# A change to a kernel

A Trainium2 kernel in raw Bass. Each change is traced through the code before it is run; then its result is given, and at the end why.

## The inputs

From the reference program:

~~~python
kernel_name = 'mk_seq_postln_d1_jaxref_r8_12b81b'
~~~

The reference program's inputs, by name, type and shape:

~~~text
L0_attn_x: float32 [16, 512, 128]
L0_attn_W1_q: float32 [64, 256]
L0_attn_W2_q: float32 [64, 256]
L0_attn_W1_k: float32 [64, 128]
L0_attn_W2_k: float32 [64, 128]
L0_attn_Wv: float32 [128, 128]
L0_attn_bv: float32 [128]
L0_attn_Wo: float32 [128, 128]
L0_attn_bo: float32 [128]
L0_ffn_Wg_s: float32 [256, 128]
L0_ffn_Wu_s: float32 [256, 128]
L0_ffn_Wd_s: float32 [128, 256]
L0_ffn_Wg: float32 [8, 256, 128]
L0_ffn_Wu: float32 [8, 256, 128]
L0_ffn_Wd: float32 [8, 128, 256]
L0_ffn_Wr: float32 [8, 128]
L0_ffn_rb: float32 [8]
~~~

## The kernel

This version passes the check below. Parts that the changes do not touch are left out, as marked.

~~~python
import concourse.bass as bass
from concourse import mybir
from contextlib import ExitStack
FP32 = mybir.dt.float32
FP16 = mybir.dt.float16
I32 = mybir.dt.int32
ALU = mybir.AluOpType
ACT = mybir.ActivationFunctionType
AX = mybir.AxisListType
P = 128
T = 512
NT = T // P
H = 16
DH = P // H
HP = H // 4
# ... lines 16 to 20 left out
NE = 8
# ... lines 22 to 28 left out
NCHUNK = 5
# ... lines 30 to 48 left out
def block_program(nc, x, W1_q, W2_q, W1_k, W2_k, Wv, bv, Wo, bo, Wg_s, Wu_s, Wd_s, Wg, Wu, Wd, Wr, rb, out):
    NB = x.shape[0]
    ctx = ExitStack()
    with ctx:
# ... lines 53 to 85 left out
        qkT = sb1("qkT", [P, 2, HP, 2, T], FP16)
        probs = sb1("probs", [P, 2, NCHUNK, CHUNK])
        oT_raw = sb1("oT_raw", [P, HP, T])
# ... lines 89 to 131 left out
        proj_full = sem("proj_full"); proj_read = sem("proj_read")
        prodB_done = sem("prodB_done"); prodB_read = sem("prodB_read")
        feat_done = sem("feat_done"); featT_full = sem("featT_full"); featT_read = sem("featT_read")
        s_full = sem("s_full"); s_exp = sem("s_exp"); masked = sem("masked"); pv_done = sem("pv_done")
        o_read = sem("o_read")
        outT_full = sem("outT_full"); outT_read = sem("outT_read")
# ... lines 138 to 144 left out
        logit_full = sem("logit_full"); logit_read = sem("logit_read"); tanh_done = sem("tanh_done")
        picks_done = sem("picks_done"); rank_full = sem("rank_full"); rank_read = sem("rank_read")
        rows_ready = sem("rows_ready"); rows_out = [sem("rows_out0"), sem("rows_out1")]; mate_done = sem("mate_done"); bv_spread = sem("bv_spread")
        loads = [
            (w_nat[0:64, 0, :], W1_q[:, 0:P]), (w_nat[64:128, 0, :], W1_k),
            (w_nat[0:64, 1, :], W2_q[:, 0:P]), (w_nat[64:128, 1, :], W2_k),
            (w_nat[:, 2, :], Wv), (w_nat[0:64, 3, :], W1_q[:, P:2 * P]), (w_nat[64:128, 3, :], W2_q[:, P:2 * P]),
            (w_nat[:, 4, :], Wo),
            (bv_col[:, :], bv.rearrange("(p o) -> p o", o=1)),
            (bo_bc[:, :], bo.partition_broadcast(P)), (wr_raw[:, :], Wr), (rb_bc[:, :], rb.partition_broadcast(P)),
        ]
        CONSTS = 11 + NE
        PEEL = 4
        def over_batches(eng, body):
            body(0, 0, True, False)
            for b in range(1, PEEL):
                body(b, b % 2, False, False)
            with eng.Fori(PEEL // 2, NB // 2 - 1) as i:
                body(2 * i, 0, False, False)
                body(2 * i + 1, 1, False, False)
            body(NB - 2, 0, False, False)
# ... lines 166 to 171 stand in the diff
            q_one, k_one = (p12[:, one, s].rearrange("p t h c -> p (t h) c") for s in range(2))
            for i, l0, n in ((0, 0, 3), (1, 3, 2), (2, 5, 1)):
                yield d[:, 0, :, l0:l0 + n], q_many[:, :, i + 1:4], spread(q_one[:, :, i:i + 1], 2, n)
            for j, l0, n in ((1, 0, 1), (2, 1, 2), (3, 3, 3)):
                yield d[:, 1, :, l0:l0 + n], spread(k_many[:, :, j:j + 1], 2, n), k_one[:, :, 0:n]
        block_scope = ExitStack()
        block = block_scope.enter_context(nc.Block())
        @block.sync
        def _(sp):
            for dst, src in loads:
                sp.dma_start(dst, src).then_inc(wts_in, 16)
            for par in range(2):
                sp.sem_inc(x1_out[par], 16)
                sp.sem_inc(x1T_out[par], 16)
            def body(b, par, first, last):
                if routes(b):
                    store_x1(b - 2, par)
# ... lines 189 to 206 left out
        def _(pool):
# ... lines 208 to 241 left out
            def dispatch(c, par, tiles):
                if tiles[0] == 0:
                    pool.wait_ge(rows_ready, c + 1)
                    pool.sem_inc(parted, 1)
                for t in tiles:
                    for k in range(2):
                        pool.indirect_dma_start(
                            out=rows_dram, in_=xrow[:, par, t, k, :], in_offset=None,
                            out_offset=bass.IndirectOffsetOnAxis(ap=slot_i[:, par, k, t:t + 1], axis=0),
                            bounds_check=TAIL - 1, oob_is_err=False).then_inc(rows_out[par], 16)
            def line_products(c):
                pool.wait_ge(proj_read, NT * (c + 1))
                pool.wait_ge(prodB_read, c)
                for dst, many, one in products(prodB, 0, 1):
                    pool.tensor_tensor(dst, many, one, ALU.mult).then_inc(prodB_done, 1)
            def inv_std(c):
                pool.wait_ge(var_done, c + 1)
                pool.tensor_tensor(rstd[:, :], vareps[:, :], minus_half[:, :], ALU.pow).then_inc(rstd_done, 1)
            def mask(b, g, chunks=range(NCHUNK)):
                for c in chunks:
                    pool.wait_ge(s_exp, NCHUNK * HP * b + NCHUNK * g + c + 1)
                    pool.sem_inc(parted, 1)
                    for col, n, step in SQUARES[c]:
                        v = probs[:, g % 2, c, col:col + (n - 1) * step + P] if step == P or n == 1 else None
                        if v is None:
                            v = probs[:, g % 2, c, col:col + n * step].rearrange("p (n k) -> p n k", n=n)[:, :, 0:P]
                        else:
                            v = v.rearrange("p (n k) -> p n k", n=n)
                        pool.affine_select(out=v, in_=v, compare_op=ALU.is_ge, fill=0.0, base=0,
# ... lines 271 to 297 stand in the diff
            dispatch(NB - 1, 1, range(NT))
            for par in range(2):
                pool.wait_ge(rows_out[par], 2 * NT * 16 * NB // 2 + 16)
        NMASK = sum(len(v) for v in SQUARES.values())
        NPROD = 6
        @block.tensor
        def _(pe):
            pe.wait_ge(consts, CONSTS)
            pe.wait_ge(wts_in, 16 * len(loads))
            for j in range(5):
                if j >= 2:
                    pe.wait_ge(wT_read, j - 1)
                pe.transpose(W[j % 2][:, 0:P], w_nat[:, j, :], ident[:, :]).then_inc(wT_full, 1)
            def transpose_x(c, par):
                pe.wait_ge(xin_in[par], 16 * (c // 2 + 1) if isinstance(c, int) else 16 * ((c - par) // 2 + 1))
                for t in range(NT):
                    mm = pe.transpose(W0[:, t * P:(t + 1) * P], x_in[:, par, t, :], ident[:, :])
                mm.then_inc(xT_full, 1)
            def project(c, t):
                w = W[(t + 1) % 2]
                if t == 0:
                    pe.wait_ge(xT_read, c + 1)
                if t >= 2:
                    pe.wait_ge(proj_read, NT * c + t - 1)
                pe.matmul(w[:, 0:3 * P], xT[:, 1 + t * P:1 + (t + 1) * P], w_allT[:, :], start=True, stop=False,
                          skip_group_check=True)
                pe.matmul(w[:, 0:2 * P].rearrange("p (a n) -> p a n", a=2)[:, :, 0:H * 4], xT[:, t * P:(t + 1) * P],
                          w_prevT[:, :].rearrange("p (a n) -> p a n", a=2), start=False, stop=True,
                          skip_group_check=True)\
                    .then_inc(proj_full, 1)
            def transpose_feat(c, g):
# ... lines 329 to 335 stand in the diff
                        first = s * NT * H + t * H + 4 * g
                        mm = pe.transpose(w[:, s, t * P:(t + 1) * P],
                                          feat[:, first:first + 4, :].rearrange("p h f -> p (h f)"), ident16[:, :])
                mm.then_inc(featT_full, 1)
            MATES = len(BANK_MATE)
            mates = [0]
            def scores(b, par, g, chunks):
                if chunks[0] == 0:
                    mates[0] = 0
                for c in chunks:
                    n = NCHUNK * HP * b + NCHUNK * g + c
                    if not (isinstance(n, int) and n < 2):
                        pe.wait_ge(s_exp, n - 1)
                    if c == 0:
                        pe.wait_ge(featT_read, HP * b + g + 1)
                    for (j, kb), (cc, col) in PIECES.items():
                        if cc == c:
                            q = qkT[32 * j:32 * j + 32, par, g, 0, kb * P:T]
                            k = qkT[32 * j:32 * j + 32, par, g, 1, kb * P:(kb + 1) * P]
                            if (j, kb) in BANK_MATE:
                                mates[0] += 1
                                pe.wait_ge(mate_done, MATES * (HP * b + g) + mates[0])
                            mm = pe.matmul(S[(g + c) % 2][:, col:col + T - kb * P], k, q, start=True, stop=True)
                            if (j, kb) in BANK_MATE.values():
                                mm.then_inc(mate_done, 1)
                    mm.then_inc(s_full, 1)
            def weigh(b, par, g, blocks):
                n = HP * b + g
                if blocks[0] == 0:
                    pe.wait_ge(masked, NMASK * (n + 1))
                    if not (isinstance(n, int) and n < 2):
                        pe.wait_ge(o_read, n - 1)
                for kb in blocks:
                    for j in range(4):
                        c, col = PIECES[(j, kb)]
                        mm = pe.matmul(O[g % 2][32 * j:32 * j + 32, kb * P:T], v_aug[:, par, kb, 4 * g + j, :],
                                       probs[:, g % 2, c, col:col + T - kb * P], start=(kb == 0), stop=(kb == NT - 1),
                                       skip_group_check=True)
                if blocks[-1] == NT - 1:
# ... lines 375 to 387 stand in the diff
                    mm = pe.transpose(W[(t + 1) % 2][:, g * P:(g + 1) * P], oT_raw[:, g, t * P:(t + 1) * P], ident[:, :])
                mm.then_inc(outT_full, 1)
            def transpose_o(c):
                pe.wait_ge(outT_read, NT * (c + 1))
                for t in range(NT):
                    mm = pe.transpose(W0[:, t * P:(t + 1) * P], o_tok[:, t, :], ident[:, :])
                mm.then_inc(oT_full, 1)
            def project_out(c):
                pe.wait_ge(oT_read, c + 1)
                for t in range(NT):
                    mm = pe.matmul(W0[:, t * P:(t + 1) * P], oT[:, t * P:(t + 1) * P], w_oT[:, :], start=True, stop=True)
                mm.then_inc(y_full, 1)
            pe.wait_ge(wT_read, 5)
            pe.wait_ge(bv_spread, 1)
            pe.matmul(W1[:, 0:P], bv_cols[:, :], w_oT[:, :], start=True, stop=True).then_inc(wT_full, 1)
            pe.transpose(W0[:, 0:NE], wr_raw[:, :], ident[0:NE, 0:NE]).then_inc(wT_full, 1)
            pe.wait_ge(wT_read, 7)
            transpose_x(0, 0)
            for t in range(NT):
                project(0, t)
# ... lines 408 to 417 stand in the diff
                for s in range(2):
                    for t in range(NT):
                        mm = pe.transpose(w[:, s, t * P:(t + 1) * P], halves[:, t, s * P:(s + 1) * P], ident16[:, :])
                mm.then_inc(x1T_full, 1)
            def router(c, par):
                pe.wait_ge(x1T_read, c + 1)
                for t in range(NT):
                    for n, (a, w) in enumerate(((0, 0), (0, 1), (1, 0))):
                        mm = pe.matmul(W1[:, t * NE:(t + 1) * NE], x1T[:, par, a, t * P:(t + 1) * P], wr_T[:, w, :],
                                       start=(n == 0), stop=(n == 2))
# ... lines 428 to 433 stand in the diff
                    n = NT - t
                    src = spread(picks[:, t:t + 1, :], 1, n)
                    mm = pe.matmul(W1[:, (t + 1) * NE:(NT + 1) * NE].rearrange("p (n e) -> p n e", n=n), ones16[:, :],
                                   src, start=False, stop=(t == NT - 1), skip_group_check=True)
                mm.then_inc(rank_full, 1)
            def body(b, par, first, last):
# ... lines 440 to 525 stand in the diff
                act.wait_ge(proj_full, NT * c + t + 1)
                if t == 0:
                    act.wait_ge(prodB_done, NPROD * c)
                    act.wait_ge(prodB_read, c)
                    if not (isinstance(c, int) and c < 2):
                        act.wait_ge(pv_done, HP * (c - 1))
                act.copy(p12[:, :, :, t].rearrange("p a s h c -> p (a s) (h c)"),
                         W[(t + 1) % 2][:, 0:2 * P].rearrange("p (a n) -> p a n", a=4))
                act.copy(v_aug[:, par, t, :, 0:DH], W[(t + 1) % 2][:, 2 * P:3 * P].rearrange("p (h d) -> p h d", d=DH))\
                    .then_inc(proj_read, 1)
            def exps(b, g, chunks):
                for c in chunks:
                    n = HP * b + g
                    act.wait_ge(s_full, NCHUNK * n + c + 1)
                    if c == 0 and not (isinstance(n, int) and n < 2):
                        act.wait_ge(pv_done, n - 1)
                    act.activation(probs[:, g % 2, c, :], S[(g + c) % 2][:, :], ACT.Exp,
                                   scale=-SCALE / SPLIT_UP ** 2).then_inc(s_exp, 1)
            def copy_out(b, g):
                act.wait_ge(pv_done, HP * b + g + 1)
                if g == 0:
                    act.wait_ge(outT_full, NT * b)
                act.copy(oT_raw[:, g, :], O[g % 2][:, :]).then_inc(o_read, 1)
            def copy_oT(c):
                act.wait_ge(oT_full, c + 1)
                act.copy(oT[:, :], W0[:, :]).then_inc(oT_read, 1)
            def copy_x1T(c, par):
                act.wait_ge(x1T_full, c + 1)
                act.wait_ge(x1T_out[par], 16 * ((c - par) // 2) + 16)
                act.copy(x1T[:, par].rearrange("p s n -> p (s n)"), W1[:, :].bitcast(FP16)).then_inc(x1T_read, 1)
            def tanh_logits(c):
                act.wait_ge(logit_read, c + 1)
                act.activation(rt["prob"][:, :, :], rt["logit"][:, :, :], ACT.Tanh, scale=0.5).then_inc(tanh_done, 1)
            def load_x(c, par):
                act.wait_ge(xres_done, c - 1) if not (isinstance(c, int) and c < 2) else None
                act.dma_start(x_in[:, par], x[bass.ds(c, 1)].rearrange("a (t p) d -> p (a t) d", p=P))\
                    .then_inc(xin_in[par], 16)
            load_x(0, 0)
            load_x(1, 1)
# ... lines 565 to 609 stand in the diff
            def chain(ins):
                ins.then_inc(dve_step, 1)
                count[0] += 1
                dve.wait_ge(dve_step, base[0] + count[0])
            dve.wait_ge(consts, CONSTS)
            for j in range(5):
                dve.wait_ge(wT_full, j + 1)
                src = W[j % 2][:, 0:P]
                if j == 2:
                    ins = dve.tensor_copy(w_allT[:, 2 * P:3 * P], src)
                elif j == 4:
                    ins = dve.tensor_copy(w_oT[:, :], src)
                else:
                    src = src.rearrange("p (s h c) -> p s h c", s=2, c=4)
                    dst = (w_allT[:, j * P:(j + 1) * P] if j < 2 else w_prevT[:, :])\
                        .rearrange("p (s h c) -> p s h c", s=2, c=4)
                    for c in range(4):
# ... lines 627 to 633 left out
            dve.wait_ge(wT_full, 6)
            dve.tensor_tensor(bo_bc[:, :], W1[:, 0:P], bo_bc[:, :], ALU.add).then_inc(wT_read, 1)
            dve.wait_ge(wT_full, 7)
            dve.tensor_scalar(wr_T[:, 0, :], W0[:, 0:NE], UP, None, ALU.mult).then_inc(rank_read, 1)
            dve.wait_ge(rank_read, 1)
            dve.scalar_tensor_tensor(out=wr_T[:, 1, :], in0=W0[:, 0:NE], scalar=UP, in1=wr_T[:, 0, :], op0=ALU.mult,
                                     op1=ALU.subtract).then_inc(wT_read, 1)
            dve.tensor_copy(iota_e[:, :, :], iota_i[:, :, :])
            dve.tensor_copy(rb4[:, :, :], spread(rb_bc[:, :].rearrange("p (o e) -> p o e", o=1), 1, NT))
            dve.wait_ge(wT_read, 7)
            def copy_xT(c):
                dve.wait_ge(xT_full, c + 1)
                dve.wait_ge(proj_full, NT * c)
                dve.tensor_copy(xT[:, 1:T + 1], W0[:, :]).then_inc(xT_read, 1)
            def lines_a(c):
                dve.wait_ge(proj_read, NT * (c + 1))
# ... lines 650 to 655 stand in the diff
                chain(ins)
                chain(dve.tensor_reduce(nrm[:, :], prodB[:, :, :], AX.X, ALU.add))
            def lines_b(c):
                chain(dve.tensor_scalar(nrm[:, :], nrm[:, :], 1e-24, None, ALU.max))
                dve.tensor_scalar(nhalf[:, :], nrm[:, :], -0.5, None, ALU.mult)
                chain(dve.tensor_scalar(rs_b[:, :].bitcast(I32), nrm[:, :].bitcast(I32), 1, None,
                                        ALU.logical_shift_right))
                chain(dve.tensor_scalar(rs_a[:, :].bitcast(I32), rs_b[:, :].bitcast(I32), -1.0, float(0x5f3759df),
                                        ALU.mult, ALU.add))
                for _ in range(3):
                    chain(dve.tensor_tensor(rs_b[:, :], rs_a[:, :], rs_a[:, :], ALU.mult))
                    chain(dve.tensor_tensor(rs_b[:, :], rs_b[:, :], nhalf[:, :], ALU.mult))
                    chain(dve.scalar_tensor_tensor(out=rs_a[:, :], in0=rs_b[:, :], scalar=1.5, in1=rs_a[:, :],
                                                   op0=ALU.add, op1=ALU.mult))
            def lines_c(c):
                rs = spread(rs_a[:, :].rearrange("p (h o) -> p h o", o=1), 2, LINE)
                chain(dve.scalar_tensor_tensor(out=prodB[:, :, :], in0=prodA[:, :, :], scalar=SPLIT_UP, in1=rs,
                                               op0=ALU.mult, op1=ALU.mult))
                dve.wait_ge(featT_full, HP * c)
# ... lines 675 to 682 left out
            def copy_feat(c, par, g):
                dve.wait_ge(featT_full, HP * c + g + 1)
                dve.tensor_copy(qkT[:, par, g, :, :].rearrange("p s n -> p (s n)"),
                                W[(g + 1) % 2][:, :].bitcast(FP16)).then_inc(featT_read, 1)
            def normalise(c, t):
# ... lines 688 to 690 left out
                dve.tensor_tensor(o_tok[:, t, :].rearrange("p (h d) -> p h d", d=DH), w[:, :, 0:DH],
                                  spread(rden[:, t, :].rearrange("p (h o) -> p h o", o=1), 2, DH), ALU.mult)\
                    .then_inc(outT_read, 1)
# ... lines 694 to 707 left out
            def norm_out(c, par):
                dve.wait_ge(rstd_done, c + 1)
                dve.wait_ge(x1_out[par], 16 * ((c - par) // 2) + 16)
                for t in range(NT):
                    ins = dve.tensor_scalar(x1[:, par, t, :], ysum[:, t, :], meanvar[:, t, 0:1], rstd[:, t:t + 1],
                                            ALU.subtract, ALU.mult)
                ins.then_inc(x1_done, 1)
            def split(c, par):
                dve.wait_ge(x1_done, c + 1)
                dve.wait_ge(rows_out[par], 2 * NT * 16 * ((c - par) // 2) + 16)
                h = xrow[:, par, :, 0, 0:P].bitcast(FP16)
                chain(dve.tensor_scalar(h[:, :, 0:P], x1[:, par, :, :], UP, None, ALU.mult))
                chain(dve.scalar_tensor_tensor(out=h[:, :, P:2 * P], in0=x1[:, par, :, :], scalar=UP,
                                               in1=h[:, :, 0:P], op0=ALU.mult, op1=ALU.subtract))
                dve.tensor_copy(xrow[:, par, :, 1, 0:P], xrow[:, par, :, 0, 0:P]).then_inc(split_done, 1)
            def read_logits(c):
                dve.wait_ge(logit_full, c + 1)
                dve.scalar_tensor_tensor(out=rt["logit"][:, :, :], in0=W1[:, 0:NT * NE].rearrange("p (t e) -> p t e", t=NT),
                                         scalar=1.0 / UP ** 2, in1=rb4[:, :, :], op0=ALU.mult, op1=ALU.add)\
                    .then_inc(logit_read, 1)
            def choose(c, par):
# ... lines 729 to 747 left out
            def slots(c, par):
                dve.wait_ge(rank_full, c + 1)
                slot = rt["slot"][:, :, :]
                chain(dve.tensor_tensor(slot, W1[:, 0:NT * NE].rearrange("p (t e) -> p t e", t=NT),
                                        spread(next_slot[:, :].rearrange("p (o e) -> p o e", o=1), 1, NT), ALU.add))
                dve.tensor_tensor(next_slot[:, :], next_slot[:, :], W1[:, NT * NE:(NT + 1) * NE], ALU.add)\
                    .then_inc(rank_read, 1)
                for k in range(2):
                    ins = dve.tensor_tensor(oneslot[:, k], one[:, k], slot, ALU.mult)
                chain(ins)
                chain(dve.tensor_reduce(slot_f[:, :, :], oneslot[:, :, :, :], AX.X, ALU.add))
                dve.tensor_copy(slot_i[:, par], slot_f[:, :, :]).then_inc(rows_ready, 1)
            def add_bias(c, par):
                dve.wait_ge(xT_full, c + 1)
                dve.tensor_tensor(xres[:, par, :, :], x_in[:, par, :, :],
                                  spread(bo_bc[:, :].rearrange("p (o n) -> p o n", o=1), 1, NT), ALU.add)\
# ... lines 764 to 787 stand in the diff
                    read_logits(b - 2)
# ... lines 789 to 804 stand in the diff
            body(0, 0, True, False)
            for b in range(1, PEEL):
                body(b, b % 2, False, False)
            start = base[0]
            with dve.Fori(PEEL // 2, NB // 2 - 1) as i:
                base[0] = start + (i - PEEL // 2) * (2 * per)
                body(2 * i, 0, False, False)
                assert count[0] == per, count[0]
                body(2 * i + 1, 1, False, False)
                assert count[0] == per
            base[0] = start + (NB // 2 - 1 - PEEL // 2) * 2 * per
# ... lines 816 to 825 stand in the diff
            norm_out(NB - 1, 1)
            split(NB - 1, 1)
            slots(NB - 2, 0)
            read_logits(NB - 1)
            choose(NB - 1, 1)
            slots(NB - 1, 1)
        block_scope.close()
        phase1.close()
        NX = NE + 1
        NSH = NTOK // UNIT
        NRT = 2 * NTOK // UNIT + NE
        NRING = 4
        phase2 = ctx.enter_context(ExitStack())
        def sb2(name, shape, dt=FP32):
            return phase2.enter_context(nc.sbuf_tensor(name, shape, dt))
        w_raw = sb2("w_raw", [P, NX, 6, P])
# ... lines 842 to 906 left out
        def _(sp):
# ... lines 908 to 910 left out
            def body(u, n, r, i, shared):
                if shared:
                    if not isinstance(i, int):
# ... lines 914 to 921 left out
                if isinstance(u, int) and u == NSH:
# ... lines 923 to 929 left out
                if not isinstance(i, int):
# ... lines 931 to 958 left out
        def _(pool):
# ... lines 960 to 975 left out
            def finish(b, par, i):
                pool.wait_ge(z_in[par], 32 * (i + 1))
                if not isinstance(i, int):
# ... lines 979 to 988 left out
        def _(pe):
# ... lines 990 to 998 left out
            def gate_up(u, r, xT, e):
                if not (isinstance(u, int) and u < 2):
# ... lines 1001 to 1006 left out
            def weights(e, w, k):
                if isinstance(e, int):
                    return w_T[:, e, w, k, :]
                return w_T[:, bass.ds(e, 1), w, k, :].rearrange("p o n -> p (o n)")
            def down(u, r, e, shared):
                pe.wait_ge(lo_done, u + 1)
                if isinstance(u, int) and u < NSH + 2:
                    if u >= 2:
                        pe.wait_ge(acc_done, u - 1)
                elif not shared:
# ... lines 1017 to 1029 left out
            def transposes(n, r, i):
                pe.wait_ge(rt_in[r], 16 * (i + 1))
                if not (isinstance(n, int) and n < 2):
# ... lines 1033 to 1039 left out
            def body(u, n, r, i, shared):
                first = isinstance(n, int) and n == 0
                if shared:
                    pe.wait_ge(sh_in[r], 32 * (i + 1))
                    gate_up(u, r, xT_sh[:, r], 0)
                    if not first:
                        down(u - 1, r - 1, 0, True)
                    return
                if first:
# ... lines 1049 to 1054 left out
                if not first:
                    before = pe.value_load(unit_expert[0:1, bass.ds(n - 1, 1)], min_val=1, max_val=NE)
                    down(u - 1, r - 1, before, False)
                if not (isinstance(n, int) and n == NRT - 1):
# ... lines 1059 to 1074 left out
            last = pe.value_load(unit_expert[0:1, NRT - 1:NRT], min_val=1, max_val=NE)
            down(NSH + NRT - 1, R - 1, last, False)
        @block2.scalar
        def _(act):
# ... lines 1079 to 1090 left out
            def body(u, n, r, i, shared):
                act.wait_ge(gu_full, u + 1)
                if not (isinstance(u, int) and u < 2):
# ... lines 1094 to 1096 left out
                if not shared and not (isinstance(n, int) and n == 0):
                    send(n - 1, (r - 1) % NRING, i if r else i - 1)
                act.wait_ge(hid_done, u + 1)
                if not (isinstance(u, int) and u < 2):
# ... lines 1101 to 1104 left out
            def finish(b, par, i):
                act.wait_ge(shift_done, b + 1)
                if not isinstance(i, int):
# ... lines 1108 to 1118 left out
        def _(dve):
# ... lines 1120 to 1156 left out
            def copy_xT(n, r):
                dve.wait_ge(xT2_full, n + 1)
                if not (isinstance(n, int) and n < 2):
                    dve.wait_ge(gu_full, NSH + n - 1)
                dve.tensor_copy(xT_rt[:, r % 2].rearrange("p s m -> p (s m)"), W[r % 2][:, 0:UNIT].bitcast(FP16))\
                    .then_inc(xT2_read, 1)
            def add_shared(n, r):
                dve.wait_ge(down_full, n + 1)
                dst = acc[:, bass.ds(2 * n, 2), :] if not isinstance(n, int) else acc[:, 2 * n:2 * n + 2, :]
# ... lines 1166 to 1168 left out
            def body(u, n, r, i, shared):
                par = r % 2
                first = isinstance(n, int) and n == 0
                dve.wait_ge(gate_tanh, u + 1)
                if not (isinstance(u, int) and u < 2):
# ... lines 1174 to 1180 left out
                if shared and not first:
                    add_shared(n - 1, r - 1 if r else NRING - 1)
                if not shared:
                    if first:
                        add_shared(NSH - 1, NRING - 1)
                    if not (isinstance(n, int) and n == NRT - 1):
                        copy_xT(n + 1, r + 1)
# ... lines 1188 to 1197 left out
            copy_xT(0, 0)
# ... lines 1199 to 1207 left out
            def finish(b, par, i):
                base[0], count[0] = at + PER2 * b, 0
                dve.wait_ge(zsum_done, b + 1)
                if not isinstance(i, int):
                    dve.wait_ge(res_done, b - 1)
                src = acc[:, NT * b:NT * (b + 1), :] if isinstance(b, int) else acc[:, bass.ds(NT * b, NT), :]
# ... lines 1214 to 1250 left out
~~~

## The check

Each version is built for the chip and then run in the instruction-level simulator with its race detector on. The run must end, and the outputs must be finite and agree with the reference within bounds. A version can fail by a data race, a semaphore race, a deadlock, NaN or inf, wrong values, a read of memory that it has not written, or a refusal by the build. The simulator fills memory that was never written with NaN and refuses most reads of bytes that still belong to an earlier tile. The race detector takes semaphore waits and drains, with what follows from them, as order. Queue order serves between TensorE's matmuls and transposes, except in the row-tile case below; on another engine it does not order a compute instruction's write after an earlier compute instruction's read, whatever the distance. It also counts as data races, when nothing orders them, two engines on one PSUM bank and 32-partition quadrant, reads included; two matmuls from different row tiles of one tiling mode into one bank and quadrant; and two Pool instructions in which different Q7 cores both read or both write the same 16 partitions, the cores being counted from each operand's start partition. A wait on an engine's compute instruction covers its earlier compute instructions. Most reads of SBUF or PSUM bytes last written under another tensor's name are refused, padding included.

## Change 1, to the kernel above

~~~diff
--- before.py
+++ after.py
@@ -166,6 +166,10 @@
             body(NB - 1, 1, False, True)
         def routes(b):
             return not (isinstance(b, int) and b < 2)
+        def sends(b):
+            return not (isinstance(b, int) and b < 3)
+        def ahead(b):
+            return not (isinstance(b, int) and b + 2 >= NB)
         def products(dst, many, one):
             d = dst[:, :, :].rearrange("p (s h) l -> p s h l", s=2)
             q_many, k_many = (p12[:, many, s].rearrange("p t h c -> p (t h) c") for s in range(2))
@@ -271,27 +275,23 @@
                                            pattern=[[0, n], [1, P]], channel_multiplier=-1).then_inc(masked, 1)
             line_products(0)
             def body(b, par, first, last):
-                sends = not (isinstance(b, int) and b < 3)
+                if routes(b):
+                    inv_std(b - 2)
                 mask(b, 0)
-                if sends:
-                    dispatch(b - 3, 1 - par, (0,))
-                mask(b, 1, (0, 1))
+                mask(b, 1, (0,))
                 if not last:
                     line_products(b + 1)
-                mask(b, 1, (2, 3, 4))
-                if sends:
-                    dispatch(b - 3, 1 - par, (1,))
-                mask(b, 2, (0, 1))
-                if sends:
-                    dispatch(b - 3, 1 - par, (2,))
-                mask(b, 2, (2, 3, 4))
-                mask(b, 3, (0, 1))
-                if sends:
-                    dispatch(b - 3, 1 - par, (3,))
-                mask(b, 3, (2, 3, 4))
-                if not first:
-                    inv_std(b - 1)
+                mask(b, 1, (1, 2, 3, 4))
+                for g, t in ((2, 0), (3, 2)):
+                    mask(b, g, (0,))
+                    if sends(b):
+                        dispatch(b - 3, 1 - par, (t,))
+                    mask(b, g, (1, 2))
+                    if sends(b):
+                        dispatch(b - 3, 1 - par, (t + 1,))
+                    mask(b, g, (3, 4))
             over_batches(pool, body)
+            inv_std(NB - 2)
             dispatch(NB - 3, 1, range(NT))
             inv_std(NB - 1)
             dispatch(NB - 2, 0, range(NT))
@@ -329,7 +329,7 @@
                 w = W[(g + 1) % 2][:, :].bitcast(FP16).rearrange("p (s n) -> p s n", s=2)
                 if g == 0:
                     pe.wait_ge(feat_done, c + 1)
-                else:
+                elif g >= 2 or isinstance(c, int) and c == 0:
                     pe.wait_ge(featT_read, HP * c + g - 1)
                 for s in range(2):
                     for t in range(NT):
@@ -375,13 +375,13 @@
                     mm.then_inc(pv_done, 1)
             def transpose_out(c, t, after):
                 if t == 0:
-                    if isinstance(c, int) and c == NB - 1:
-                        pe.wait_ge(rank_read, c)
                     pe.wait_ge(o_read, HP * (c + 1))
                     if after:
                         pe.wait_ge(proj_read, NT * (c + 3))
                     else:
+                        pe.wait_ge(featT_read, HP * NB)
                         pe.wait_ge(y_read, c)
+                        pe.wait_ge(logit_read, c - 1)
                 elif t > 1:
                     pe.wait_ge(outT_read, NT * c + t - 1)
                 for g in range(HP):
@@ -408,10 +408,12 @@
             pe.wait_ge(proj_read, NT)
             for g in range(HP):
                 transpose_feat(0, g)
+            pe.wait_ge(featT_read, HP)
+            transpose_x(1, 1)
             def transpose_x1(c, par):
                 pe.wait_ge(split_done, c + 1)
                 pe.wait_ge(rank_read, c + 1)
-                if not (isinstance(c, int) and c == NB - 1):
+                if not sends(c + 2):
                     pe.wait_ge(outT_read, NT * (c + 1) + 3)
                 halves = xrow[:, par, :, 0, 0:P].bitcast(FP16)
                 w = W1[:, :].bitcast(FP16).rearrange("p (s n) -> p s n", s=2)
@@ -428,6 +430,8 @@
                 mm.then_inc(logit_full, 1)
             def ranks(c):
                 pe.wait_ge(picks_done, c + 1)
+                if not (isinstance(c, int) and c > NB - 3):
+                    pe.wait_ge(outT_read, NT * (c + 2) + 3)
                 pe.matmul(W1[:, 0:NT * NE], tri[:, :], picks[:, :, :].rearrange("p t e -> p (t e)"), start=True,
                           stop=False, skip_group_check=True)
                 for t in range(NT):
@@ -440,86 +444,87 @@
                 def logits(g, c):
                     scores(b, par, g, (c,))
                 logits(0, 0)
+                if not last:
+                    project(b + 1, 0)
+                logits(0, 1)
+                if not last:
+                    project(b + 1, 1)
+                logits(0, 2)
                 if not first:
                     weigh(b - 1, 1 - par, 3, (0,))
-                logits(0, 1)
+                logits(0, 3)
                 if not first:
                     weigh(b - 1, 1 - par, 3, (1, 2, 3))
-                if not last:
-                    pe.wait_ge(featT_read, HP * (b + 1))
-                    transpose_x(b + 1, 1 - par)
-                logits(0, 2)
-                if routes(b):
-                    pe.wait_ge(rank_read, b - 1)
-                if not last:
-                    project(b + 1, 0)
-                logits(0, 3)
-                if not last:
-                    project(b + 1, 1)
                 logits(0, 4)
                 if not last:
                     project(b + 1, 2)
+                    project(b + 1, 3)
                 logits(1, 0)
-                weigh(b, par, 0, (0,))
-                logits(1, 1)
-                weigh(b, par, 0, (1, 2, 3))
-                if not last:
-                    project(b + 1, 3)
-                logits(1, 2)
                 if not first:
                     transpose_out(b - 1, 0, not last)
                     transpose_out(b - 1, 1, not last)
-                logits(1, 3)
+                logits(1, 1)
                 if not first:
                     transpose_out(b - 1, 2, not last)
                     transpose_out(b - 1, 3, not last)
+                logits(1, 2)
+                weigh(b, par, 0, (0,))
+                logits(1, 3)
+                weigh(b, par, 0, (1, 2, 3))
                 logits(1, 4)
+                if sends(b):
+                    ranks(b - 3)
+                if not first:
+                    transpose_o(b - 1)
+                logits(2, 0)
                 if routes(b):
                     transpose_x1(b - 2, par)
-                logits(2, 0)
+                logits(2, 1)
+                if not first:
+                    project_out(b - 1)
+                logits(2, 2)
                 weigh(b, par, 1, (0,))
-                logits(2, 1)
+                logits(2, 3)
                 weigh(b, par, 1, (1, 2, 3))
-                logits(2, 2)
-                if not first:
-                    transpose_o(b - 1)
-                logits(2, 3)
+                logits(2, 4)
                 if routes(b):
                     router(b - 2, par)
-                if not first:
-                    project_out(b - 1)
-                logits(2, 4)
                 logits(3, 0)
-                weigh(b, par, 2, (0,))
+                if not last:
+                    if first:
+                        pe.wait_ge(proj_read, 2 * NT)
+                    if routes(b):
+                        pe.wait_ge(logit_read, b - 1)
+                    transpose_feat(b + 1, 0)
                 logits(3, 1)
-                weigh(b, par, 2, (1, 2, 3))
-                if routes(b):
-                    pe.wait_ge(logit_read, b - 1)
                 if not last:
                     if not first:
                         pe.wait_ge(y_read, b)
-                    else:
-                        pe.wait_ge(proj_read, 2 * NT)
-                for g in range(3):
-                    if not last:
-                        transpose_feat(b + 1, g)
-                    logits(3, 2 + g)
+                    transpose_feat(b + 1, 1)
+                logits(3, 2)
+                weigh(b, par, 2, (0,))
+                logits(3, 3)
+                weigh(b, par, 2, (1, 2, 3))
+                logits(3, 4)
                 if not last:
+                    transpose_feat(b + 1, 2)
                     transpose_feat(b + 1, 3)
-                if routes(b):
-                    if not last:
-                        pe.wait_ge(featT_read, HP * (b + 1) + 3)
-                    ranks(b - 2)
+                    if ahead(b):
+                        pe.wait_ge(featT_read, HP * (b + 2))
+                        transpose_x(b + 2, par)
             over_batches(pe, body)
             weigh(NB - 1, 1, 3, (0, 1, 2, 3))
             for t in range(NT):
                 transpose_out(NB - 1, t, False)
+            ranks(NB - 3)
+            transpose_x1(NB - 2, 0)
             transpose_o(NB - 1)
+            router(NB - 2, 0)
             project_out(NB - 1)
-            for c in (NB - 2, NB - 1):
-                transpose_x1(c, c % 2)
-                router(c, c % 2)
-                ranks(c)
+            ranks(NB - 2)
+            transpose_x1(NB - 1, 1)
+            router(NB - 1, 1)
+            ranks(NB - 1)
         @block.scalar
         def _(act):
             def copy_projection(c, par, t):
@@ -565,45 +570,45 @@
             for t in range(NT):
                 copy_projection(0, 0, t)
             def body(b, par, first, last):
-                if not first and not last:
-                    load_x(b + 1, 1 - par)
-                exps(b, 0, (0, 1, 2))
+                if ahead(b):
+                    load_x(b + 2, par)
+                exps(b, 0, (0,))
+                if not last:
+                    copy_projection(b + 1, 1 - par, 0)
+                exps(b, 0, (1,))
+                if not last:
+                    copy_projection(b + 1, 1 - par, 1)
+                exps(b, 0, (2, 3))
                 if not first:
                     copy_out(b - 1, 3)
-                exps(b, 0, (3,))
-                if not last:
-                    copy_projection(b + 1, 1 - par, 0)
                 exps(b, 0, (4,))
                 if not last:
-                    copy_projection(b + 1, 1 - par, 1)
-                exps(b, 1, (0,))
-                if not last:
                     copy_projection(b + 1, 1 - par, 2)
-                exps(b, 1, (1,))
-                if not last:
                     copy_projection(b + 1, 1 - par, 3)
-                exps(b, 1, (2, 3))
+                exps(b, 1, (0, 1, 2, 3))
                 copy_out(b, 0)
                 exps(b, 1, (4,))
+                if not first:
+                    copy_oT(b - 1)
+                exps(b, 2, (0,))
                 if routes(b):
                     copy_x1T(b - 2, par)
-                exps(b, 2, (0, 1, 2))
+                exps(b, 2, (1, 2, 3))
                 copy_out(b, 1)
-                if not first:
-                    copy_oT(b - 1)
-                exps(b, 2, (3, 4))
+                exps(b, 2, (4,))
                 exps(b, 3, (0, 1))
                 if routes(b):
                     tanh_logits(b - 2)
-                exps(b, 3, (2,))
+                exps(b, 3, (2, 3))
                 copy_out(b, 2)
-                exps(b, 3, (3, 4))
+                exps(b, 3, (4,))
             over_batches(act, body)
             copy_out(NB - 1, 3)
+            copy_x1T(NB - 2, 0)
             copy_oT(NB - 1)
-            for c in (NB - 2, NB - 1):
-                copy_x1T(c, c % 2)
-                tanh_logits(c)
+            tanh_logits(NB - 2)
+            copy_x1T(NB - 1, 1)
+            tanh_logits(NB - 1)
         @block.vector
         def _(dve):
             base, count = [0], [0]
@@ -650,6 +655,7 @@
                 for dst, many, one in products(prodA, 1, 0):
                     ins = dve.tensor_tensor(dst, many, one, ALU.mult)
                 chain(ins)
+            def lines_a2(c):
                 dve.wait_ge(prodB_done, NPROD * (c + 1))
                 chain(dve.tensor_tensor(prodA[:, :, :], prodA[:, :, :], prodB[:, :, :], ALU.subtract))
                 ins = dve.tensor_tensor(prodB[:, :, :], prodA[:, :, :], prodA[:, :, :], ALU.mult)
@@ -764,24 +770,30 @@
                     .then_inc(xres_done, 1)
             copy_xT(0)
             lines_a(0)
+            lines_a2(0)
             lines_b(0)
             lines_c(0)
             for g in range(HP):
                 copy_feat(0, 0, g)
+            copy_xT(1)
             add_bias(0, 0)
             def body(b, par, first, last):
                 count[0] = 0
-                if not last:
-                    copy_xT(b + 1)
+                if sends(b):
+                    choose(b - 3, 1 - par)
                 if routes(b):
                     norm_out(b - 2, par)
                     split(b - 2, par)
                 if not last:
+                    add_bias(b + 1, 1 - par)
                     lines_a(b + 1)
                 if not first:
                     for t in range(NT):
                         normalise(b - 1, t)
+                if sends(b):
+                    slots(b - 3, 1 - par)
                 if not last:
+                    lines_a2(b + 1)
                     lines_b(b + 1)
                     lines_c(b + 1)
                 if routes(b):
@@ -789,16 +801,10 @@
                 if not first:
                     residual(b - 1, 1 - par)
                 if not last:
-                    copy_feat(b + 1, 1 - par, 0)
-                    copy_feat(b + 1, 1 - par, 1)
-                if routes(b):
-                    choose(b - 2, par)
-                if not last:
-                    copy_feat(b + 1, 1 - par, 2)
-                    copy_feat(b + 1, 1 - par, 3)
-                    add_bias(b + 1, 1 - par)
-                if routes(b):
-                    slots(b - 2, par)
+                    for g in range(HP):
+                        copy_feat(b + 1, 1 - par, g)
+                if ahead(b):
+                    copy_xT(b + 2)
                 base[0] = base[0] + count[0]
             per = 4 + (4 + 12 + 2) + 2 + 2 + 13 + 3
             base[0] = count[0]
@@ -816,10 +822,12 @@
             body(NB - 2, 0, False, False)
             body(NB - 1, 1, False, True)
             count[0] = 0
+            choose(NB - 3, 1)
+            norm_out(NB - 2, 0)
+            split(NB - 2, 0)
             for t in range(NT):
                 normalise(NB - 1, t)
-            norm_out(NB - 2, 0)
-            split(NB - 2, 0)
+            slots(NB - 3, 1)
             residual(NB - 1, 1)
             read_logits(NB - 2)
             choose(NB - 2, 0)
~~~

### Trace

1. The hunks in order.
   - Helpers `sends` and `ahead` are added.
   - Pool: `inv_std` moves to the next body's start, `line_products` moves, and `dispatch` is spread over groups 2 and 3.
   - PE helpers: `transpose_feat` drops its g=1 wait for c>0. `transpose_out`, `transpose_x1` and `ranks` get changed waits (W1, `rank_read`, `outT_read`, `logit_read`).
   - PE prologue: `transpose_x(1, 1)` into W0.
   - PE body: reordered. `project(b+1, 0/1)` come before `weigh(b-1, ., 3)`, `ranks` lags by one batch, and `transpose_x` runs two batches ahead.
   - ACT body: `load_x(b+2)`. `copy_projection(b+1, ., 0)` and `(…, 1)` come after exps chunks 0 and 1, and `copy_out(b-1, 3)` comes after chunk 3.
   - DVE: `lines_a` is split in two, `choose`/`slots` lag by a batch, `add_bias` moves early, and `copy_xT(b+2)` comes last.
   - Tails: reordered to match.

2. Pool. `inv_std(b - 2)` waits `var_done >= b-1`, from the residual of b-2, which DVE runs in body b-1. DVE then needs `rstd_done` in `norm_out(b-2)` of body b. No cycle: Pool reaches it after `mask(b-1, 3)`, which does not depend on DVE body b. The loop `((2, 0), (3, 2))` dispatches t = 0, 1, 2, 3, each once. `dispatch(b-3)` waits `rows_ready >= b-2`, set by `slots(b-3)` in DVE body b. Its `ranks(b-3)` stands in PE before `logits(2, 0)`, and Pool is at group 2. This closes.

3. W1 on PE, middle trip b=6.
   - `project(7, 0)`: the prior body ended with a wait on `featT_read >= HP*7`, so W1 was read.
   - `project(7, 2)`: waits `proj_read >= 4*7+1`.
   - `transpose_out(5, 0)`: waits `proj_read >= 4*8`.
   - `ranks(3)`: waits `outT_read >= 4*5+3`, so t=2 of batch 5, the last W1 user, is read.
   - `transpose_x1(4)`: waits `rank_read >= 5`, which is one initial increment plus slots 0 to 3.
   - `router(4)`: waits `x1T_read >= 5`.
   - `transpose_feat(7, 0)`: follows a wait on `logit_read >= 5`.
   Each predecessor is read first, so W1 closes.

4. W0 at the same trip. `project(7, 1)` follows `xT_read >= 8` from `project(7, 0)`. `transpose_o(5)` waits `outT_read >= 24`, `project_out(5)` waits `oT_read >= 6`, and `transpose_feat(7, 1)` follows `y_read >= 6`. The dropped `featT_read` wait at g=1 is thus covered for c>1. For c=1, `pe.wait_ge(proj_read, 2 * NT)` covers it. W0 closes.

5. `load_x(b+2, par)` waits `xres_done >= b+1`, which is `add_bias(b)`. That one itself waits `xT_full`, so both readers of `x_in[par]` are done. With `ahead`, the Fori's last b is NB-3 and loads NB-1, which is in range.

6. `add_bias(b + 1, 1 - par)` writes `xres[:, 1 - par]`. `residual(b - 1, 1 - par)`, for the batch of the same parity, now comes later in the same DVE body. Can batch b+1 overwrite batch b-1's residual input? If `residual` reads `xres[:, par]` it does: in body 1, `add_bias(2, 0)` comes before `residual(0, 0)`. The lines of `residual` are left out, so this is a strong suspicion of wrong values, not a proof. It would matter only if the run got that far.

7. ACT against PE at the start of a body. The lines are:
   - `copy_projection`, t=0: `if not (isinstance(c, int) and c < 2): act.wait_ge(pv_done, HP * (c - 1))`, which protects `v_aug[par]`.
   - `scores`: `pe.wait_ge(s_exp, n - 1)` with `n = NCHUNK * HP * b + NCHUNK * g + c`.
   - `weigh`: increments `pv_done` only under `if blocks[-1] == NT - 1:`.
   Constants: HP = 16//4 = 4, NCHUNK = 5, NT = 4.
   Can ACT's copy, now earlier, wait for a `weigh` that PE reaches only after further exps?

8. Body 0: c = 1, so the `pv_done` wait is skipped. `exps` runs 20 times, so `s_exp` = 20. PE does `weigh(0, 0, 0)`, `(…, 1)` and `(…, 2)`, so `pv_done` = 3. Group 3 of batch 0 is left to body 1.

9. Body 1, ACT: after `load_x(3)`, `exps(1, 0, (0,))` brings `s_exp` to 21. Its `pv_done` wait is n-1 = 4-1 = 3, which is met. Next is `copy_projection(2, 0, 0)`: c = 2, so `pv_done >= 4*(2-1) = 4` is needed, with `pv_done` at 3. ACT stops there, before `exps(b, 0, (1,))`.

10. Body 1, PE:
   - `logits(0, 0)`: n = 20, needs `s_exp >= 19`.
   - `project(2, 0)` runs.
   - `logits(0, 1)`: n = 21, needs 20.
   - `project(2, 1)`: t = 1, no `proj_read` wait.
   - `logits(0, 2)`: n = 22, needs 21, which is met.
   - `weigh(0, 0, 3, (0,))`: only block 0, so no `pv_done` increment.
   - `logits(0, 3)`: n = 23, needs `s_exp >= 22`.
   The value is 21, and the 22nd increment is `exps(1, 0, (1,))`, behind the stopped copy. The fourth `pv_done` comes from `weigh(0, 0, 3, (1, 2, 3))`, which stands after `logits(0, 3)` in PE's stream.

11. Could anything else break the cycle? `s_exp` is incremented in `exps` alone among the printed lines, `pv_done` in `weigh` alone. Each wait blocks its own engine's stream, and the Trainium skill says ScalarE's queue is strict FIFO; on TensorE only weight loads are pulled ahead, while matmuls keep program order. So neither increment can overtake.
   The old order avoided this. `weigh(b-1, …, (1, 2, 3))` stood after `logits(0, 1)`, and ACT's first copy stood after exps 0 to 3. The change puts the copy earlier and the `weigh` later, leaving the `pv_done` wait in place.

12. The other DVE moves, briefly. `choose(b-3)` waits on tanh from ACT body b-1. `read_logits(b-2)` comes after it, so `tanh_logits(b-2)` cannot overwrite `prob` too soon. The chain count per loop body is unchanged, so the assertion on `per` holds. `copy_xT(b+2)` waits `proj_full >= 4*(b+2)`, so `xT` is free. None of these races before body 1.

13. Ranking. The cycle of steps 9 and 10 is certain on every schedule and is met in batch 1: ACT holds at `pv_done >= 4` while PE holds at `s_exp >= 22`. The overwrite of step 6 would come in the same DVE body, but it would show only in outputs that are never finished. The forecast is a deadlock.

Verdict before the run: it deadlocks (chance of passing: 2 in 100).

### Result

The version deadlocked.

~~~text
DeadlockException: Deadlock detected!
simulate(): machine quiescent with 60 timeline(s) still parked — deadlock:
  core 0 I-1475: parked on SemWait { wait: SyncWait { sync_type: semaphore, id: 116, ant_name: Some("s_exp"), wait_mode: sem_ge_imm, wait_value: Some(22), wait_reg: None }, receive_overhead_ns: 29 }
  core 0 I-266: parked on SemWait { wait: SyncWait { sync_type: semaphore, id: 116, ant_name: Some("s_exp"), wait_mode: sem_ge_imm, wait_value: Some(22), wait_reg: None }, receive_overhead_ns: 8 }
  core 0 I-3746: parked on SemWait { wait: SyncWait { sync_type: semaphore, id: 118, ant_name: Some("pv_done"), wait_mode: sem_ge_imm, wait_value: Some(4), wait_reg: None }, receive_overhead_ns: 8 }
[cut]
~~~

## Trying a fix

Steps 9 and 10 found it: I-3746 is ACT's `pv_done` 4, and the two `s_exp` 22 waits fit PE's scores and Pool's mask; the message is cut. The closing `weigh` must precede `logits(0, 3)`. Step 6's overwrite, likely since `residual` is unprinted, needs `add_bias` late again.

~~~diff
--- before.py
+++ after.py
@@ -453,7 +453,7 @@
                 if not first:
                     weigh(b - 1, 1 - par, 3, (0,))
-                logits(0, 3)
                 if not first:
                     weigh(b - 1, 1 - par, 3, (1, 2, 3))
+                logits(0, 3)
                 logits(0, 4)
                 if not last:
@@ -786,5 +786,4 @@
                     split(b - 2, par)
                 if not last:
-                    add_bias(b + 1, 1 - par)
                     lines_a(b + 1)
                 if not first:
@@ -804,4 +803,5 @@
                     for g in range(HP):
                         copy_feat(b + 1, 1 - par, g)
+                    add_bias(b + 1, 1 - par)
                 if ahead(b):
                     copy_xT(b + 2)
~~~

PE reaches the fourth `pv_done` of batch b-1 with only `s_exp >= 20b+1` behind it, which ACT's first exps supplies, so the copy proceeds. `add_bias` follows waits that come after `y_read >= b`, and `load_x` still finds `xres_done` from the previous body. Chain counts do not change. The risk is in unprinted lines of `residual`, `choose` and the sync engine's body, whose order the first deadlock hid; a pass is likely. Chance of passing: 83 in 100.

The patched version passed the check.

The pass confirms that the cycle is gone; no chip run was made. The patch cures it: all of `weigh(b - 1, 1 - par, 3, …)` again stands before `logits(0, 3)`. It gives up the split of that `weigh` around `logits(0, 3)` and the early `add_bias`. The `add_bias` hunk rests on a guess at the left-out `residual` and was not run alone, so its need is not proven.

## Why change 1 failed

The rule is that an engine's stream cannot pass its own unmet wait, so two streams hang when each holds the other's awaited increment behind its wait. It comes from the code's waits, with the Trainium skill's in-order ScalarE queue and in-order matmuls; by those a chip would hang too (not run). Before the change, that `weigh` followed `logits(0, 1)`, and the first copy followed `copy_out(b - 1, 3)`.

The trace in hindsight. The forecast was right, and steps 9 and 10 decided it. The reached values there, 3 and 21, come from the code, not from the message.

Step 6 rests on the left-out body of `residual`, and step 12 in part on that of `choose`. The deadlock settles neither. In the patched version `add_bias(b + 1, 1 - par)` stands after `residual(b - 1, 1 - par)` and the `copy_feat` loop, so the order that was doubted is gone there. Whether the early placement alone gives wrong values was not run.

To carry over. When a reordering moves a semaphore wait earlier on one engine, or the producer of that semaphore later on another, list for the first batch with the wait active what each engine must issue before its next increment. A cycle shows when each increment stands behind the other's wait.
